# A change to a kernel

A Trainium2 kernel in raw Bass. Each change is traced through the code before it is run; then its result is given, and at the end why.

## The inputs

From the reference program:

~~~python
kernel_name = 'mk_flamingo_gated_d2_seqx_r8_b63ef2'
~~~

The reference program's inputs, by name, type and shape:

~~~text
x: float32 [8, 256, 256]
ctx_2048: float32 [8, 64, 256]
g_xattn: float32 [2]
g_ffn: float32 [2]
L0_xattn_Wq: float32 [256, 256]
L0_xattn_Wg: float32 [256, 256]
L0_xattn_bg: float32 [256]
L0_xattn_Wkv: float32 [512, 256]
L0_xattn_Wo: float32 [256, 256]
L0_ffn_router_w: float32 [8, 256]
L0_ffn_w_gate: float32 [8, 256, 176]
L0_ffn_w_up: float32 [8, 256, 176]
L0_ffn_w_down: float32 [8, 176, 256]
L0_ffn_sw_gate: float32 [256, 704]
L0_ffn_sw_up: float32 [256, 704]
L0_ffn_sw_down: float32 [704, 256]
L0_ffn_shared_gate_w: float32 [256]
L1_xattn_Wq: float32 [256, 256]
L1_xattn_bq: float32 [256]
L1_xattn_Wkv: float32 [256, 512]
L1_xattn_bkv: float32 [512]
L1_xattn_Wp: float32 [256, 256]
L1_xattn_bp: float32 [256]
L1_ffn_router_w: float32 [16, 256]
L1_ffn_gate_w: float32 [16, 176, 256]
L1_ffn_up_w: float32 [16, 176, 256]
L1_ffn_down_w: float32 [16, 256, 176]
L1_ffn_shared_gate_w: float32 [704, 256]
L1_ffn_shared_up_w: float32 [704, 256]
L1_ffn_shared_down_w: float32 [256, 704]
L1_ffn_se_gate_w: float32 [1, 256]
~~~

## The kernel

This version passes the check below. Parts that the changes do not touch are left out, as marked.

~~~python
from contextlib import ExitStack
import concourse.bass as bass
from concourse import mybir
F32 = mybir.dt.float32
F16 = mybir.dt.float16
I32 = mybir.dt.int32
U32 = mybir.dt.uint32
ACT = mybir.ActivationFunctionType
ALU = mybir.AluOpType
AX = mybir.AxisListType.X
P = 128
D = 256
C = D // P
HEADS, HD = 16, 16
MAGIC = 1.5 * 2.0 ** 23
SW = 256.0
FRAC = 1.0 / (255.0 * 128.0)
# ... lines 18 to 23 left out
def gated_flamingo(nc, a, out):
    T = a["x"].shape[0]
    NT = T // P
    CTX = a["ctxT"].shape[1]
# ... lines 28 to 32 left out
    EG = 2 * EI
# ... lines 34 to 39 left out
    E = (a["gu0"].shape[0], a["gu1"].shape[0])
    TOPK = (2, 4)
    NG = tuple(((T * TOPK[l] + E[l] * (P - 1)) // P + 1) // 2 for l in range(2))
    NS = tuple(2 * n for n in NG)
# ... lines 44 to 47 left out
    with ExitStack() as ctx:
        def sb(name, shape, dt=F32):
            return ctx.enter_context(nc.sbuf_tensor("sb_" + name, shape, dt))
        def sem(name):
            return ctx.enter_context(nc.semaphore(name))
        PS = ctx.enter_context(nc.psum_tensor("PS", [P, 8, 512], F32))
        x_sb = sb("x_sb", [P, NT, D])
        idf = sb("idf", [P, P])
        idh = sb("idh", [P, P], F16)
        ones_h = sb("ones_h", [P, P], F16)
        tri = sb("tri", [P, P], F16)
        headmask = sb("headmask", [P, P])
        lower = sb("lower", [P, 16, 16])
        IO = P + 16
        io = sb("io", [P, IO], F16)
        rid = sb("rid", [P, NT])
# ... lines 64 to 70 stand in the diff
        region = sb("region", [P, EXP_COLS], F16)
        reg32 = region[:, :].bitcast(F32)
        half = EXP_COLS // 2
# ... lines 74 to 77 left out
        sgu = sb("sgu", [P, 2, C, SG], F16)
        sdn = sb("sdn", [P, 2, SFULL + 1, D], F16)
        stg = sb("stg", [P, 4, 2 * EG])
        xnT = sb("xnT", [P, 2, C, T], F16)
# ... lines 82 to 88 stand in the diff
        svw = sb("svw", [P, C])
        brow = sb("brow", [1, 3, 2, D], F16)
        BQ, BK, BP = range(3)
# ... lines 92 to 95 left out
        tgw = sb("tgw", [P, 4])
# ... lines 97 to 102 left out
        wkh = sb("wkh", [P, 8, 512], F16)
# ... lines 104 to 107 left out
        bgh = lg[0:1, :, :].rearrange("p t e -> p (t e)")[:, 0:D].bitcast(F16).rearrange("p (h n) -> p h n", h=2)
# ... lines 109 to 111 left out
        selm = sb("selm", [P, NT + 1, 16], F16)
# ... lines 113 to 130 left out
        hi_done = sem("hi_done"); lo_done = sem("lo_done")
# ... lines 132 to 152 left out
        def at_least(eng, s, base, n):
            if isinstance(base, int) and base + n <= 0:
                return
            assert isinstance(base, int) or n > 0, "a wait on a register's value has to be positive"
            if isinstance(s, Count):
                s, n = s.sem, n + s.start
            if isinstance(base, int):
                if base + n > 0:
                    eng.wait_ge(s, base + n)
            else:
                eng.wait_ge(s, base + n)
# ... lines 164 to 170 left out
        w1v = w1f.rearrange("p (c n) -> p c n", c=C)
# ... lines 172 to 198 left out
        def mm3(out_, lhs, rhs, more=False, begun=False):
            for c in range(C):
                for n, (i, j) in enumerate(HL):
                    last = nc.tensor.matmul(out_, lhs(i, c), rhs(j, c), start=(c == 0 and n == 0 and not begun),
                                            stop=(c == C - 1 and n == 2 and not more))
            return last
        def bias_row(out_, row):
            for h in range(2):
                last = nc.tensor.matmul(out_, ones_h[0:1, :], row[0:1, h, :], start=False, stop=(h == 1))
            return last
# ... lines 209 to 247 left out
        e_h = both("e_h", NG[0])
# ... lines 249 to 252 left out
        e_y = both("e_y", NG[0])
# ... lines 254 to 310 left out
        def route_act(act, l):
            act.wait_ge(rstd_ready, 2 + 2 * l)
            at_least(act, r_nm[l], 0, 1)
            for j in range(NT // 2 + 1):
                if j < NT // 2:
                    t = 2 * j
                    nc.scalar.activation(xnf[:, t, :], x_sb[:, t, :], ACT.Identity, bias=nmr[:, t:t + 1],
                                         scale=rstd[:, t:t + 1]).then_inc(r_xn[l].sem, 1)
                if j >= 1:
                    at_least(act, r_xT[l], 0, j)
                    nc.scalar.activation(xnT[:, 0, :, (j - 1) * TB:j * TB],
                                         PS[:, (j - 1) % 2, :].rearrange("p (c n) -> p c n", c=C), ACT.Copy).then_inc(r_xh[l].sem, 1)
        def softmax_act(act, l):
            at_least(act, r_shift[l], 0, 1)
            nc.scalar.activation(ex[:, :, 0:E[l]], ex[:, :, 0:E[l]], ACT.Exp)
            nc.scalar.activation(sm[:, 1, :], lg[:, :, E[l]], ACT.Exp, scale=-1.0).then_inc(r_exp[l].sem, 1)
        def route_dve(dve, l):
# ... lines 328 to 331 left out
            def normalise(t):
                nc.vector.tensor_scalar(xnf[:, t, :], x_sb[:, t, :], mv[:, t, 0:1], rstd[:, t:t + 1],
                                        ALU.subtract, ALU.mult).then_inc(r_xd[l].sem, 1)
            normalise(1)
            for j in range(NT // 2 + 1):
                if j + 1 < NT // 2:
                    normalise(2 * j + 3)
                if j < NT // 2:
                    at_least(dve, r_xh[l], 0, j + 1)
                    nc.vector.tensor_tensor(xnT[:, 1, :, j * TB:(j + 1) * TB], PS[:, j % 2, :].rearrange("p (c n) -> p c n", c=C),
                                            xnT[:, 0, :, j * TB:(j + 1) * TB], ALU.subtract).then_inc(r_xl[l].sem, 1)
                if j >= 1:
                    at_least(dve, r_lg[l], 0, j)
                    nc.vector.tensor_scalar(lg[:, 2 * j - 2:2 * j, 0:n + 1],
                                            PS[:, 2 + (j - 1) % 2, 0:2 * (n + 1)].rearrange("p (i e) -> p i e", i=2),
                                            1 / SW, None, ALU.mult).then_inc(r_lgc[l].sem, 1)
        def choose_dve(dve, l, k):
# ... lines 349 to 356 left out
            if k == 0:
                nc.vector.tensor_tensor(ex[:, :, 0:n], src, bc(sm[:, 0, :], n), ALU.subtract).then_inc(r_shift[l].sem, 1)
# ... lines 359 to 486 left out
        def table_dma(sp, l):
            for j in range(NT // 2):
                at_least(sp, r_xn[l], 0, j + 1)
                at_least(sp, r_xd[l], 0, j + 1)
                sp.dma_start(token_rows(xw[l], 2 * j, 2, slice(0, D)), xnf[:, 2 * j:2 * j + 2, :]).then_inc(stored[l].sem, 16)
# ... lines 492 to 498 left out
        def combine_dma(sp, l):
# ... lines 500 to 508 left out
            for t in range(NT):
                if t + CR < NT:
                    load(t + CR)
                if l == 1:
                    at_least(sp, c_used[l], 0, t + 1)
                    sp.dma_start(out.rearrange("(t p) d -> t p d", p=P)[t], x_sb[:, t, :]).then_inc(out_done, 16)
# ... lines 515 to 540 left out
        def ffn_pe(pe, l):
# ... lines 542 to 587 left out
            def group(base, s):
                u = s % 2
                if inside(base, s, 0, NG[l] - 1):
                    transposes(base, s + 1)
                if inside(base, s, 0, NG[l]):
                    e = experts(base, s)
                    at_least(pe, e_xl[l], base, s + 1)
                    for n in range(2):
                        last = mm3(PS[:, 2 * u + n, 0:EG], lambda i, c: wkh[:, 2 * u + i, (2 * n + c) * P:(2 * n + c + 1) * P],
# ... lines 597 to 599 left out
                if inside(base, s, 1, NG[l] + 1):
                    at_least(pe, e_h[l], base, s)
                    for n in range(2):
                        for c in range(C):
                            last = nc.tensor.transpose(PS[0:EC, 6, (2 * n + c) * P:(2 * n + c + 1) * P],
                                                       wk1[:, 3 - u, n * EI + c * EC:n * EI + (c + 1) * EC], idf[:, :])
                    last.then_inc(e_hT[l].sem, 1)
                if inside(base, s, 2, NG[l] + 2):
                    e = experts(base, s - 2)
                    at_least(pe, e_y[l], base, s - 2)
                    for n in range(2):
                        last = mm3(PS[:, 7, n * D:(n + 1) * D],
                                   lambda i, c: wkh[0:EC, 4 + 2 * u + i, (2 * n + c) * P:(2 * n + c + 1) * P],
                                   lambda h, c: DN[l][:, bass.ds(e[n], 1), h, c, :].rearrange("p o n -> p (o n)"))
                    last.then_inc(e_d[l].sem, 1)
            transposes(0, 0)
# ... lines 616 to 621 stand in the diff
                u, r = s % 2, (P if s % KSH < SFULL else SREM)
                at_least(act, s_gu[l], 0, s + 1)
                at_least(act, s_h[l], 0, s - 1)
                nc.scalar.activation(wk1[0:r, u, :], PS[0:r, 2 * u, :], ACT.Silu, scale=1 / SW).then_inc(s_silu[l].sem, 1)
            def shared_high(s):
# ... lines 627 to 629 left out
                nc.scalar.activation(wkh[0:r, s % HR, :], wk1[0:r, 2 + u, :], ACT.Copy).then_inc(s_hh[l].sem, 1)
# ... lines 631 to 637 left out
            def high_x(base, s):
                at_least(act, e_xT[l], base, s + 1)
                nc.scalar.activation(wkh[:, 2 * (s % 2), :], PS[:, 4 + s % 2, :], ACT.Copy).then_inc(e_xh[l].sem, 1)
            def group(base, s):
                u = s % 2
                if inside(base, s, 0, NG[l] - 1):
                    high_x(base, s + 1)
                if inside(base, s, 0, NG[l]):
                    at_least(act, e_gu[l], base, s + 1)
                    at_least(act, e_h[l], base, s - 1)
                    nc.scalar.activation(wk1[:, u, 0:EG].rearrange("p (n i) -> p n i", n=2), PS[:, 2 * u:2 * u + 2, 0:EI],
                                         ACT.Silu, scale=1 / SW).then_inc(e_silu[l].sem, 1)
                if inside(base, s, 1, NG[l] + 1):
                    at_least(act, e_hT[l], base, s)
                    nc.scalar.activation(wkh[0:EC, 6 - 2 * u, :], PS[0:EC, 6, :], ACT.Copy).then_inc(e_hh[l].sem, 1)
            at_least(act, s_d[l], 0, NSH)
# ... lines 654 to 659 stand in the diff
            def shared_out(b):
                at_least(dve, s_d[l], 0, (b + 1) * KSH)
                dve.drain()
                for i in range(4):
                    t = 4 * b + i
                    last = nc.vector.scalar_tensor_tensor(x_sb[:, t, :], PS[:, 4 + i // 2, i % 2 * D:(i % 2 + 1) * D],
                                                          sgate[:, t:t + 1], x_sb[:, t, :], ALU.mult, ALU.add)
                last.then_inc(s_accr[l].sem, 1)
            def combine(t):
# ... lines 669 to 673 left out
                for k in range(2):
                    dve.drain()
                    last = nc.vector.scalar_tensor_tensor(x_sb[:, t, :], y[:, k, :], tga[:, l:l + 1],
                                                          x_sb[:, t, :], ALU.mult, ALU.add)
                last.then_inc(c_used[l].sem, 1)
            def shared_product(s):
# ... lines 680 to 685 left out
                nc.vector.scalar_tensor_tensor(wk1[0:r, 2 + u, :], up, 1 / SW, wk1[0:r, u, :],
                                               ALU.mult, ALU.mult).then_inc(s_h[l].sem, 1)
            def shared_low(s):
# ... lines 689 to 691 left out
                nc.vector.tensor_tensor(wkh[0:r, HR + s % HR, :], wk1[0:r, 2 + u, :], wkh[0:r, s % HR, :],
                                        ALU.subtract).then_inc(s_hl[l].sem, 1)
# ... lines 694 to 701 left out
            def low_x(base, s):
                at_least(dve, e_xh[l], base, s + 1)
                nc.vector.tensor_tensor(wkh[:, 2 * (s % 2) + 1, :], PS[:, 4 + s % 2, :], wkh[:, 2 * (s % 2), :],
                                        ALU.subtract).then_inc(e_xl[l].sem, 1)
# ... lines 706 to 711 left out
            def group(base, s):
                u = s % 2
                if inside(base, s, 0, NG[l] - 1):
                    low_x(base, s + 1)
                if inside(base, s, 0, NG[l]):
# ... lines 717 to 721 left out
                    last.then_inc(e_h[l].sem, 1)
                if inside(base, s, 1, NG[l] + 1):
                    at_least(dve, e_hh[l], base, s)
                    nc.vector.tensor_tensor(wkh[0:EC, 7 - 2 * u, :], PS[0:EC, 6, :], wkh[0:EC, 6 - 2 * u, :],
                                            ALU.subtract).then_inc(e_hl[l].sem, 1)
                if inside(base, s, 2, NG[l] + 2):
                    at_least(dve, e_d[l], base, s - 1)
                    at_least(dve, e_st[l][u], base * 16, 32 * ((s - 2) // 2))
                    nc.vector.tensor_copy(yb[u], PS[:, 7, :]).then_inc(e_y[l].sem, 1)
# ... lines 731 to 736 stand in the diff
                    stats(*range(t - 3, t + 1))
            if l == 0:
# ... lines 739 to 741 left out
        p_k = sem("p_k"); p_kq = sem("p_kq"); p_kT = sem("p_kT"); p_kd = sem("p_kd")
        q_xn = sem("q_xn"); q_xT = sem("q_xT"); q_xh = sem("q_xh"); q_xl = sem("q_xl"); q_ps = sem("q_ps")
        q_frac = sem("q_frac"); q_int = sem("q_int"); q_T = sem("q_T"); q_ready = sem("q_ready")
        h_qk = sem("h_qk"); h_max = sem("h_max"); h_exp = sem("h_exp"); h_int = sem("h_int"); h_pT = sem("h_pT")
        h_pc_act = sem("h_pc_act"); h_pc_dve = sem("h_pc_dve"); h_pv = sem("h_pv")
# ... lines 747 to 753 stand in the diff
            return n // PAIRS * len(ON_ACT) + sum(1 for p in ON_ACT if p < n % PAIRS)
        def wait_copied(eng, n):
# ... lines 756 to 761 left out
        o_n = xn32[:, 3 * D:4 * D]
        q_hl = xn32[:, 4 * D:5 * D].bitcast(F16).rearrange("p (h n) -> p h n", h=2)
        o_hl = xn32[:, 5 * D:6 * D].bitcast(F16).rearrange("p (h n) -> p h n", h=2)
        q_i = xn32[:, 6 * D:8 * D].bitcast(F16).rearrange("p (h i d) -> p h i d", i=4, d=HD)
        q_ic = xn32[:, 6 * D:8 * D].bitcast(F16)
# ... lines 767 to 770 left out
        q_iT = [xnf[:, 12 + 2 * u:14 + 2 * u, :].rearrange("p t d -> p (t d)").bitcast(F16)
                .rearrange("p (g n) -> p g n", n=P) for u in range(2)]
        h_e = [wk1[:, 0:2], wk1[:, 2:4], xnf[:, 8:12, :].rearrange("p t d -> p (t d)").rearrange("p (h k) -> p h k", h=2),
               wkh[:, 0:4].rearrange("p a b -> p (a b)").bitcast(F32).rearrange("p (h k) -> p h k", h=2)]
        NE = len(h_e)
        h_p = [e.bitcast(F16)[:, :, ::2] for e in h_e]
        h_T = [wkh[:, 4 + 2 * u:6 + 2 * u].rearrange("p a b -> p (a b)") for u in range(2)]
        k_rows = [wkh[:, 2 * t:2 * t + 2].rearrange("p a b -> p (a b)") for t in range(KT)]
# ... lines 779 to 785 stand in the diff
        v_rows = [wk1[:, m, 0:CTX // 2].bitcast(F16) for m in range(C)]
        vf = [xnf[:, 8 + 2 * m:10 + 2 * m, :].rearrange("p r d -> p (r d)") for m in range(C)]
# ... lines 788 to 791 left out
                    last = nc.tensor.transpose(v_bank[:, m, t], v_rows[m][:, t * P:(t + 1) * P], idh[:, :])
            last.then_inc(p_vT, 1)
# ... lines 794 to 800 stand in the diff
            act.wait_ge(p_vT, 1)
            for l in range(2):
                act.wait_ge(zeroed[l], 16)
            for m in range(C):
                nc.scalar.activation(Vi[:, :, m * P:(m + 1) * P], v_bank[:, m], ACT.Copy)
        def values_dve_scales(dve):
            dve.wait_ge(p_v, 1)
            for m in range(C):
                nc.vector.tensor_scalar(vf[m], PS[:, 6 + m, :], 1 / SW, bv[:, m:m + 1], ALU.mult, ALU.add)
# ... lines 810 to 815 left out
            nc.vector.tensor_scalar(svw[:, :], sv[:, :], SW * 128.0, None, ALU.mult).then_inc(p_sv, 1)
# ... lines 817 to 823 left out
                last = nc.vector.tensor_scalar(v_rows[m], vf[m], -MAGIC, None, ALU.add)
            last.then_inc(p_vq, 1)
# ... lines 826 to 837 stand in the diff
        def keys_pe_transposes(pe):
            for t in range(KT):
                pe.wait_ge(p_kq, t // 2 + 1)
                if t >= 2:
                    pe.wait_ge(p_kd, t - 1)
                for g in range(PAIRS):
                    last = nc.tensor.transpose(PS[:, 4 + t % 2, :].bitcast(F16)[:, g * P:(g + 1) * P],
                                               k_rows[t][:, g * P:(g + 1) * P], idh[:, :])
                last.then_inc(p_kT, 1)
# ... lines 847 to 864 stand in the diff
            nc.vector.reciprocal(r_, s_)
            dve.drain()
            nc.vector.tensor_scalar(r_, r_, 1.0 / SW, None, ALU.mult)
            dve.drain()
            nc.vector.tensor_tensor(ki, k_ps, bc(r_, HD), ALU.mult)
            dve.drain()
            k2 = wk1[:, j, :]
            nc.vector.tensor_scalar(k2, k2, MAGIC, -MAGIC, ALU.add, ALU.add)
            dve.drain()
            nc.vector.tensor_tensor(ki, ki, bc(s_, HD), ALU.mult)
            dve.drain()
            kk = wkh[:, 4 * j:4 * j + 4, :].rearrange("p (t a) (b i d) -> p t (a b) i d", t=2, i=4, d=HD)
            for i in range(2):
                nc.vector.tensor_copy(kk[:, :, :, i, :], ki)
            dve.drain()
            nc.vector.tensor_tensor(kk[:, :, :, 2, :], ki, kk[:, :, :, 0, :], ALU.subtract).then_inc(p_kq, 1)
        def attn1_pe(pe):
            def queries(t):
                at_least(pe, q_xn, 0, t + 1)
                at_least(pe, q_ready, 0, t)
                for c in range(C):
                    last = nc.tensor.transpose(PS[:, 7, c * P:(c + 1) * P], q_row[:, c * P:(c + 1) * P], idf[:, :])
                last.then_inc(q_xT, 1)
# ... lines 888 to 898 stand in the diff
                last.then_inc(q_T, 1)
            def logits(s):
                t, pair, u = s // PAIRS, s % PAIRS, s % 2
                if pair == 0:
                    at_least(pe, q_ready, 0, t + 1)
# ... lines 904 to 910 stand in the diff
                u = s % 2
                at_least(pe, h_int, 0, s + 1)
                wait_copied(pe, s - 1)
                bank = PS[:, 4 + u, :].bitcast(F16)
# ... lines 915 to 919 left out
            def weighted(s):
                u, pair = s % 2, s % PAIRS
                wait_copied(pe, s + 1)
                if pair == 0:
                    at_least(pe, o_norm, 0, s // PAIRS)
                for h in range(2):
                    head = 2 * pair + h
                    for k in range(KT):
                        last = nc.tensor.matmul(PS[:, 6, D + head * HD:D + (head + 1) * HD],
                                                h_T[u][:, (h * KT + k) * P:(h * KT + k + 1) * P],
                                                Vi[:, k, head * HD:(head + 1) * HD], start=(k == 0), stop=(k == KT - 1))
# ... lines 931 to 953 stand in the diff
                t, pair = s // PAIRS, s % PAIRS
                if s + 1 < NQ:
                    logits(s + 1)
                if 1 <= s < NQ + 1:
# ... lines 958 to 972 stand in the diff
            def queries(t):
                at_least(act, q_xT, 0, t + 1)
                at_least(act, q_ps, 0, t)
                nc.scalar.activation(q_hl[:, 0, :], PS[:, 7, 0:D], ACT.Copy).then_inc(q_xh, 1)
            def query_copies(t):
                at_least(act, q_T, 0, t + 1)
                at_least(act, h_qk, 0, (t - 1) * PAIRS)
                nc.scalar.activation(q_iT[t % 2].rearrange("p g n -> p (g n)"), PS[:, 7, :].bitcast(F16),
                                     ACT.Copy).then_inc(q_ready, 1)
            def exponentials(s):
                u, pair, v = s % 2, s % PAIRS, (s // PAIRS) % 2
                at_least(act, h_max, 0, s + 1)
                at_least(act, h_pT, 0, s + 1 - NE)
                for h in range(2):
                    head = 2 * pair + h
                    nc.scalar.activation(h_e[s % NE][:, h, :], PS[:, 2 * u + h, :], ACT.Exp, bias=h_nb[u][:, h:h + 1],
                                         accum_out=o_sum[v][:, head:head + 1]).then_inc(h_exp, 1)
            def copies(s):
                at_least(act, h_pT, 0, s + 1)
                at_least(act, h_pv, 0, s - 1)
                nc.scalar.activation(h_T[s % 2], PS[:, 4 + s % 2, :].bitcast(F16), ACT.Copy, bias=-RB).then_inc(h_pc_act, 1)
# ... lines 994 to 1004 stand in the diff
                if s < NQ:
# ... lines 1006 to 1017 stand in the diff
                at_least(dve, q_xh, 0, t + 1)
                at_least(dve, q_ps, 0, t)
                nc.vector.tensor_tensor(q_hl[:, 1, :], PS[:, 7, 0:D], q_hl[:, 0, :], ALU.subtract).then_inc(q_xl, 1)
            q_ps4 = PS[:, 7, 0:D].rearrange("p (h d) -> p h d", d=HD)
            def query_scales(t):
                at_least(dve, q_ps, 0, t + 1)
                at_least(dve, q_int, 0, t - 1)
                nc.vector.tensor_reduce(q_s[t % 2], q_ps4, AX, ALU.max, apply_absolute_value=True)
            def query_fractions(t):
                v = t % 2
                dve.drain()
                nc.vector.tensor_scalar(q_s[v], q_s[v], 0.25 / SW / 127.0, 1e-8, ALU.mult, ALU.max)
                dve.drain()
                nc.vector.reciprocal(small[:, 0], q_s[v])
                dve.drain()
                at_least(dve, q_int, 0, t)
                nc.vector.tensor_tensor(q_t.rearrange("p (h d) -> p h d", d=HD), q_ps4, bc(small[:, 0], HD),
                                        ALU.mult).then_inc(q_frac, 1)
# ... lines 1036 to 1040 left out
            def copies(s):
                at_least(dve, h_pT, 0, s + 1)
                at_least(dve, h_pv, 0, s - 1)
                nc.vector.tensor_scalar(h_T[s % 2], PS[:, 4 + s % 2, :].bitcast(F16), -RB, None, ALU.add).then_inc(h_pc_dve, 1)
            def normalised(t):
                at_least(dve, h_pv, 0, (t + 1) * PAIRS)
# ... lines 1047 to 1049 left out
                nc.vector.tensor_tensor(o_n.rearrange("p (h d) -> p h d", d=HD),
                                        PS[:, 6, D:2 * D].rearrange("p (h d) -> p h d", d=HD), bc(small[:, 1], HD),
                                        ALU.mult).then_inc(o_norm, 1)
# ... lines 1053 to 1098 stand in the diff
        gu1 = [(P, a["gu1"][e].rearrange("(c p) n -> p c n", c=C), GU[1][:, e, 0], GU[1][:, e, 1]) for e in range(E[1])]
        GU_EARLY = half // (4 * EG)
        items += gu1[:GU_EARLY]
        items += [(EC, a["dn1"][e].rearrange("(c p) n -> p c n", c=2), DN[1][:, e, 0], DN[1][:, e, 1]) for e in range(E[1])]
        items += gu1[GU_EARLY:]
# ... lines 1104 to 1118 left out
        EARLY_LOADS = GU_EARLY + 3
# ... lines 1120 to 1129 left out
        def split_part(pl, n, part):
# ... lines 1131 to 1141 left out
            else:
                pl.drain()
                nc.gpsimd.tensor_tensor(lo, w, hi, ALU.subtract).then_inc(stg_split[n % 4], 1)
# ... lines 1145 to 1148 left out
        def split_items(pl, first, end):
            for n in range(first, end):
                if n < GU_EARLY:
                    load_item(pl, n + 3)
                for part in range(3):
                    split_part(pl, n, part)
        @block.sync
        def _(sp):
            sp.dma_start(ctxf.rearrange("p (c n) -> p c n", c=C),
                         a["ctxT"].rearrange("(c p) n -> p c n", c=C)).then_inc(ld_ctx, 16)
            sp.dma_start(w0f.rearrange("p (c n) -> p c n", c=C),
                         a["wa0"].rearrange("(c p) n -> p c n", c=C)).then_inc(ld_w0, 16)
            sp.dma_start(x_sb[:, :, :], a["x"].rearrange("(t p) d -> p t d", p=P)).then_inc(ld_x, 16)
# ... lines 1162 to 1167 left out
            sp.dma_start(w1f.rearrange("p (c n) -> p c n", c=C),
                         a["wa1"].rearrange("(c p) n -> p c n", c=C)).then_inc(ld_w1, 16)
# ... lines 1170 to 1202 left out
        def split_on_pool(pl, slot, seen, cols, hi, lo, rows=P):
# ... lines 1204 to 1208 left out
            return nc.gpsimd.tensor_tensor(lo, w, hi, ALU.subtract).then_inc(stg_split[slot], 1)
# ... lines 1210 to 1230 left out
        BEFORE_KEYS = GU_EARLY + 2
        def attn1_pool(pl):
            def queries(t):
                at_least(pl, q_xT, 0, t)
                nc.gpsimd.tensor_scalar(q_row, x_sb[:, t, :], rstd[:, t:t + 1], nmr[:, t:t + 1],
                                        ALU.mult, ALU.add).then_inc(q_xn, 1)
            def query_integers(t):
                q3 = q_t.rearrange("p (h d) -> p h d", d=HD)
                at_least(pl, q_frac, 0, t + 1)
                nc.gpsimd.tensor_scalar(q_t, q_t, 0.25 / SW, MAGIC, ALU.mult, ALU.add)
                pl.drain()
                nc.gpsimd.tensor_scalar(q_t, q_t, 1.0, -MAGIC, ALU.mult, ALU.add)
                pl.drain()
                nc.gpsimd.tensor_tensor(q3, q3, bc(q_s[t % 2], HD), ALU.mult)
                pl.drain()
                at_least(pl, q_T, 0, t)
                for i in (0, 2):
                    nc.gpsimd.tensor_scalar(q_i[:, :, i, :], q3, 1.0, 0.0, ALU.mult, ALU.add)
                pl.drain()
                nc.gpsimd.tensor_tensor(q_i[:, :, 1, :], q3, q_i[:, :, 0, :], ALU.subtract).then_inc(q_int, 1)
            def integers(s):
                at_least(pl, h_exp, 0, 2 * (s + 1))
# ... lines 1253 to 1272 stand in the diff
            nc.gpsimd.memset(mhalf[:, :], -0.5)
            nc.gpsimd.memset(idf[:, :], 0.0)
# ... lines 1275 to 1278 left out
            whole = xnf[:, NT - 1, :].bitcast(I32)
# ... lines 1280 to 1285 left out
            nc.gpsimd.affine_select(out=idf[:, :], in_=idf[:, :], compare_op=ALU.not_equal, fill=1.0, base=0,
# ... lines 1287 to 1289 left out
            hm = headmask[:, :].rearrange("p (b d) -> p b d", d=HD)
            nc.gpsimd.affine_select(out=hm, in_=hm, compare_op=ALU.is_ge, fill=0.0, base=0,
                                    pattern=[[-HD, P // HD], [0, HD]], channel_multiplier=1)
# ... lines 1293 to 1300 left out
            nc.gpsimd.affine_select(out=hm, in_=hm, compare_op=ALU.is_ge, fill=0.0, base=HD - 1,
                                    pattern=[[HD, P // HD], [0, HD]], channel_multiplier=-1)
            nc.gpsimd.tensor_copy(idh[:, :], idf[:, :])
            pl.drain().then_inc(const_ready, 1)
            pl.wait_ge(ld_small, 112)
            nc.gpsimd.tensor_scalar(bg[:, :], bg[:, :], SW, 0.0, ALU.mult, ALU.add)
            nc.gpsimd.tensor_scalar(brow32, brow32, SW, 0.0, ALU.mult, ALU.add)
            pl.drain()
            nc.gpsimd.tensor_copy(bgh[:, 0, :], bg[:, :])
            nc.gpsimd.tensor_copy(brow[:, :, 0, :], brow32)
            pl.drain()
            nc.gpsimd.tensor_tensor(bgh[:, 1, :], bg[:, :], bgh[:, 0, :], ALU.subtract)
            nc.gpsimd.tensor_tensor(brow[:, :, 1, :], brow32, brow[:, :, 0, :], ALU.subtract)
# ... lines 1314 to 1317 left out
            inverse_deviation(0)
            split_layer0(pl)
# ... lines 1320 to 1325 stand in the diff
            ffn_pool(pl, 1)
        @block.scalar
        def _(act):
            act.wait_ge(ld_ctx, 16)
            nc.scalar.activation(ctxT[:, 0].rearrange("p c n -> p (c n)"), ctxf, ACT.Copy).then_inc(hi_done, 1)
            act.wait_ge(ld_w0, 16)
            for cols in W0_PARTS:
# ... lines 1333 to 1339 stand in the diff
                act.wait_ge(ld_small, 112)
                nc.scalar.activation(tg[:, :], g4[:, :], ACT.Tanh).then_inc(tg_ready, 1)
            for t in range(KT + 1):
                u = t % 2
                if t < KT:
# ... lines 1345 to 1347 left out
                    nc.scalar.activation(wk1[:, 2 * u, 0:D], PS[:, u, 0:D], ACT.Exp, scale=1 / SW)
                    nc.scalar.activation(wk1[:, 2 * u, D:2 * D], PS[:, u, 0:D], ACT.Relu, scale=1 / SW)
                    nc.scalar.activation(wkh[:, 2 * u, 0:D], PS[:, u, D:2 * D], ACT.Copy, scale=1 / SW).then_inc(kv_parts, 1)
                    act.wait_ge(kv_k, t + 1)
                    nc.scalar.activation(wkh[:, 2 * u + 1, 0:D], wk1[:, 2 * u + 1, 0:D], ACT.Copy).then_inc(kv_kh, 1)
                if t == 0:
                    high_w1()
                for b in (2 * t - 2, 2 * t - 1) if t >= 1 else ():
                    act.wait_ge(sum_f, b + 1)
                    nc.scalar.activation(KV[:, 0, b].rearrange("p m k e -> p (m k e)"), la_t[b % 2],
                                         ACT.Copy).then_inc(sum_hi, 1)
# ... lines 1359 to 1371 left out
            def high_x(base, s):
                at_least(act, a_xT, base, s + 1)
                nc.scalar.activation(la_x[s % 2][0], PS[:, 0, :], ACT.Copy).then_inc(a_xh, 1)
            def batch(s):
# ... lines 1376 to 1379 left out
                if 3 <= s < NB + 3:
                    at_least(act, a_ogT, 0, s - 2)
                    at_least(act, a_out, 0, s - 3)
                    nc.scalar.activation(la_oh, PS[:, 5, :], ACT.Copy).then_inc(a_ogh, 1)
                if s < NB:
# ... lines 1385 to 1389 left out
                    nc.scalar.activation(la_t[s % 2], PS[:, 2, :], ACT.Tanh, scale=0.5 / SW).then_inc(a_act, 1)
                    at_least(act, a_phi, 0, s + 1)
                    at_least(act, a_nd, 0, s)
                    nc.scalar.activation(la_ph, la_phi, ACT.Copy).then_inc(a_phih, 1)
# ... lines 1394 to 1409 left out
        def _(dve):
            dve.wait_ge(hi_done, 1)
            nc.vector.tensor_tensor(ctxT[:, 1].rearrange("p c n -> p (c n)"), ctxf,
                                    ctxT[:, 0].rearrange("p c n -> p (c n)"), ALU.subtract).then_inc(lo_done, 1)
            for n, cols in enumerate(W0_PARTS):
                dve.wait_ge(hi_done, n + 2)
                nc.vector.scalar_tensor_tensor(wa0[:, 1, :, cols], w0v[:, :, cols], SW, wa0[:, 0, :, cols],
# ... lines 1417 to 1423 stand in the diff
                    nc.vector.scalar_tensor_tensor(rw[l][:, 1].rearrange("p c n -> p (c n)"), rwf[l], SW,
                                                   rw[l][:, 0].rearrange("p c n -> p (c n)"), ALU.mult, ALU.subtract)
                dve.wait_ge(tg_ready, 1)
                nc.vector.tensor_scalar(tgw[:, :], tg[:, :], 1 / SW, None, ALU.mult)
                dve.drain()
                nc.vector.tensor_scalar(tga[:, :], tgw[:, 2:4], 1 / HW, None, ALU.mult)
                nc.vector.tensor_scalar(tg[:, 0:1], tgw[:, 0:1], 0.5, None, ALU.mult)
            dve.wait_ge(const_ready, 2)
            def keys_halves(t):
# ... lines 1433 to 1436 left out
                nc.vector.scalar_tensor_tensor(wkh[:, 2 * u, D:2 * D], PS[:, u, D:2 * D], 1 / SW, wkh[:, 2 * u, 0:D],
                                               ALU.mult, ALU.subtract)
                dve.wait_ge(kv_kh, t + 1)
                nc.vector.tensor_tensor(wkh[:, 2 * u + 1, D:2 * D], wk1[:, 2 * u + 1, 0:D], wkh[:, 2 * u + 1, 0:D],
                                        ALU.subtract).then_inc(kv_kl, 1)
            def sums(t):
                dve.drain()
                dve.wait_ge(sum_ps, t + 1)
                pair = (2 * t, 2 * t + 1)
                for b in pair:
# ... lines 1447 to 1469 left out
            def low_x(base, s):
                at_least(dve, a_xh, base, s + 1)
                nc.vector.tensor_tensor(la_x[s % 2][1], PS[:, 0, :], la_x[s % 2][0], ALU.subtract).then_inc(a_xl, 1)
            def batch(s):
# ... lines 1474 to 1477 left out
                if 3 <= s < NB + 3:
                    at_least(dve, a_ogh, 0, s - 2)
                    nc.vector.tensor_tensor(la_ol, PS[:, 5, :], la_oh, ALU.subtract).then_inc(a_ogl, 1)
# ... lines 1481 to 1508 left out
                if s < NB:
                    at_least(dve, a_phih, 0, s + 1)
                    at_least(dve, a_nd, 0, s)
                    nc.vector.tensor_tensor(la_pl, la_phi, la_ph, ALU.subtract).then_inc(a_phil, 1)
# ... lines 1513 to 1663 left out
~~~

## The check

Each version is built for the chip and then run in the instruction-level simulator with its race detector on. The run must end, and the outputs must be finite and agree with the reference within bounds. A version can fail by a data race, a semaphore race, a deadlock, NaN or inf, wrong values, a read of memory that it has not written, or a refusal by the build. The simulator fills memory that was never written with NaN and refuses most reads of bytes that still belong to an earlier tile.

## Change 1, to the kernel above

~~~diff
--- before.py
+++ after.py
@@ -64,7 +64,8 @@
         pio = sb("pio", [P, 1])
         mhalf = sb("mhalf", [P, NT])
         wa0 = sb("wa0", [P, 2, C, 5 * D], F16)
-        wa1 = sb("wa1", [P, 2, C, 4 * D], F16)
+        wqp = sb("wqp", [P, 2, C, 2 * D], F16)
+        wkv = sb("wkv", [P, 2, C, 2 * D], F16)
         rw = [sb(f"rw{l}", [P, 2, C, E[l] + 1], F16) for l in range(2)]
         ctxT = sb("ctxT_hl", [P, 2, C, CTX], F16)
         EXP_COLS = 16 * (2 * C * EG + 2 * 2 * D)
@@ -82,7 +83,7 @@
         KV = xnT[:, :, :, :].rearrange("p h c t -> p h (c t)").rearrange(
             "p h (b m k e) -> p h b m k e", b=NB, m=C, k=2)
         xnf = sb("xnf", [P, NT, D])
-        kT = xnf[:, 0:8, :].rearrange("p t d -> p (t d)").bitcast(F16).rearrange("p (g k) -> p g k", k=CTX)
+        kT = [w[:, :, :, :].rearrange("p h c n -> p (h c n)").rearrange("p (g k) -> p g k", k=CTX) for w in (ctxT, wkv)]
         Vi = sb("Vi", [P, KT, D], F16)
         zero = Vi[:, :, :].rearrange("p t d -> p (t d)").bitcast(F32)
         sv = sb("sv", [P, C])
@@ -616,6 +617,10 @@
             steps(pe, NG[l] + 2, XR, XR, 3, group)
             pe.drain().then_inc(experts_used, 1)
             if l == 0:
+                at_least(pe, e_h[0], 0, NG[0])
+                at_least(pe, e_y[0], 0, NG[0])
+                keys_pe_products(pe)
+                keys_pe_transposes(pe)
                 meet(pe, 3)
         def ffn_act(act, l):
             def shared_silu(s):
@@ -654,6 +659,7 @@
             high_x(0, 0)
             steps(act, NG[l] + 1, 2, 4, 2, group)
             if l == 0:
+                keys_act(act)
                 meet(act, 3)
         def ffn_dve(dve, l):
             n_ = E[l]
@@ -731,6 +737,9 @@
             dve.drain()
             low_x(0, 0)
             steps(dve, NG[l] + 2, XR, XR, 3, group)
+            if l == 0:
+                for j in range(2):
+                    keys_dve(dve, j)
             for t in range(NT):
                 combine(t)
                 if l == 0 and t % 4 == 3:
@@ -747,7 +756,7 @@
         o_norm = sem("o_norm"); o_T = sem("o_T"); o_hi = sem("o_hi"); o_lo = sem("o_lo"); o_y = sem("o_y"); o_x = sem("o_x")
         PAIRS = HEADS // 2
         NQ = NT * PAIRS
-        STEPS = (NT + 1) * PAIRS + 2
+        STEPS = (NT + 1) * PAIRS + 1
         RB, RB_BITS = 1024.0, float(0x6400)
         ON_ACT = (1,)
         def act_copies(n):
@@ -779,7 +788,7 @@
         def values_pe_products(pe):
             pe.wait_ge(lo_done, 5)
             for m in range(C):
-                last = mm3(PS[:, 6 + m, :], lambda i, c: wa1[:, i, c, 2 * D + m * P:2 * D + (m + 1) * P],
+                last = mm3(PS[:, 6 + m, :], lambda i, c: wkv[:, i, c, D + m * P:D + (m + 1) * P],
                            lambda j, c: ctxT[:, j, c, :])
             last.then_inc(p_v, 1)
         v_bank = PS[:, 7, :].bitcast(F16).rearrange("p (m t n) -> p m t n", m=C, t=KT)
@@ -794,7 +803,7 @@
         def values_act_weights(act):
             act.wait_ge(p_sv, 1)
             for c in range(C):
-                last = nc.scalar.activation(wa1[:, 0, c, 3 * D:4 * D], w1v[:, c, 3 * D:4 * D], ACT.Copy,
+                last = nc.scalar.activation(wqp[:, 0, c, D:2 * D], w1v[:, c, 3 * D:4 * D], ACT.Copy,
                                             scale=svw[:, c:c + 1])
             last.then_inc(p_wh, 1)
         def values_act_copies(act):
@@ -826,12 +835,12 @@
         def values_dve_weights(dve):
             dve.wait_ge(p_wh, 1)
             for c in range(C):
-                nc.vector.scalar_tensor_tensor(wa1[:, 1, c, 3 * D:4 * D], w1v[:, c, 3 * D:4 * D], svw[:, c:c + 1],
-                                               wa1[:, 0, c, 3 * D:4 * D], ALU.mult, ALU.subtract)
+                nc.vector.scalar_tensor_tensor(wqp[:, 1, c, D:2 * D], w1v[:, c, 3 * D:4 * D], svw[:, c:c + 1],
+                                               wqp[:, 0, c, D:2 * D], ALU.mult, ALU.subtract)
         def keys_pe_products(pe):
             for t in range(KT):
                 mm3(PS[:, t, 0:D], lambda i, c: ctxT[:, i, c, t * P:(t + 1) * P],
-                    lambda j, c: wa1[:, j, c, D:2 * D], more=True)
+                    lambda j, c: wkv[:, j, c, 0:D], more=True)
                 last = bias_row(PS[:, t, 0:D], brow[:, BK])
                 if t % 2 == 1:
                     last.then_inc(p_k, 1)
@@ -847,18 +856,22 @@
         def keys_act(act):
             for t in range(KT):
                 act.wait_ge(p_kT, t + 1)
-                nc.scalar.activation(kT[:, :, t * P:(t + 1) * P],
-                                     PS[:, 4 + t % 2, :].bitcast(F16).rearrange("p (g n) -> p g n", n=P),
-                                     ACT.Copy).then_inc(p_kd, 1)
+                for i in range(2):
+                    last = nc.scalar.activation(kT[i][:, :, t * P:(t + 1) * P],
+                                                PS[:, 4 + t % 2, i * 256:(i + 1) * 256].bitcast(F16)
+                                                .rearrange("p (g n) -> p g n", n=P), ACT.Copy)
+                last.then_inc(p_kd, 1)
         def keys_dve(dve, j):
             def by_head(ap):
                 return ap.rearrange("p t (h d) -> p t h d", d=HD)
+            dve.drain()
             dve.wait_ge(p_k, j + 1)
-            dve.drain()
             ki = by_head(wk1[:, j, :].rearrange("p (t n) -> p t n", t=2))
             k_ps = by_head(PS[:, 2 * j:2 * j + 2, 0:D])
             s_, r_ = sm[:, 8:10, :], sm[:, 10:12, :]
             nc.vector.tensor_reduce(s_, k_ps, AX, ALU.max, apply_absolute_value=True)
+            if j == 0:
+                nc.vector.memset(wkh[:, :, :].rearrange("p a (b i d) -> p (a b) i d", i=4, d=HD)[:, :, 3, :], 0.0)
             dve.drain()
             nc.vector.tensor_scalar(s_, s_, 1.0 / SW / 127.0, 1e-8, ALU.mult, ALU.max)
             dve.drain()
@@ -888,11 +901,10 @@
             def query_products(t):
                 at_least(pe, q_xl, 0, t + 1)
                 mm3(PS[:, 7, 0:D], lambda i, c: q_hl[:, i, c * P:(c + 1) * P],
-                    lambda j, c: wa1[:, j, c, 0:D], more=True)
+                    lambda j, c: wqp[:, j, c, 0:D], more=True)
                 bias_row(PS[:, 7, 0:D], brow[:, BQ]).then_inc(q_ps, 1)
             def query_transposes(t):
                 at_least(pe, q_int, 0, t + 1)
-                at_least(pe, o_x, 0, t - 2)
                 for g in range(PAIRS):
                     last = nc.tensor.transpose(PS[:, 7, :].bitcast(F16)[:, g * P:(g + 1) * P],
                                                q_ic[:, g * P:(g + 1) * P], idh[:, :])
@@ -904,7 +916,7 @@
                 for h in range(2):
                     at_least(pe, h_exp, 0, 2 * (s - 2) + h + 1)
                     r = slice(64 * h, 64 * h + 64)
-                    last = nc.tensor.matmul(PS[:, 2 * u + h, :], q_iT[t % 2][r, pair, :], kT[r, pair, :],
+                    last = nc.tensor.matmul(PS[:, 2 * u + h, :], q_iT[t % 2][r, pair, :], kT[pair // 4][r, pair % 4, :],
                                             start=True, stop=True)
                 last.then_inc(h_qk, 1)
             def values(s):
@@ -931,23 +943,18 @@
                 last.then_inc(h_pv, 1)
             def output_transposes(t):
                 at_least(pe, o_norm, 0, t + 1)
-                at_least(pe, q_frac, 0, min(t + 4, NT))
-                at_least(pe, q_ready, 0, min(t + 3, NT))
+                at_least(pe, o_x, 0, t)
                 for c in range(C):
-                    last = nc.tensor.transpose(PS[:, 7, c * P:(c + 1) * P], o_n[:, c * P:(c + 1) * P], idf[:, :])
+                    last = nc.tensor.transpose(PS[:, 6, c * P:(c + 1) * P], o_n[:, c * P:(c + 1) * P], idf[:, :])
                 last.then_inc(o_T, 1)
             def project(t):
                 at_least(pe, o_lo, 0, t + 1)
-                mm3(PS[:, 7, 0:D], lambda i, c: o_hl[:, i, c * P:(c + 1) * P],
-                    lambda j, c: wa1[:, j, c, 3 * D:4 * D], more=True)
-                bias_row(PS[:, 7, 0:D], brow[:, BP]).then_inc(o_y, 1)
-            keys_pe_products(pe)
+                mm3(PS[:, 6, 0:D], lambda i, c: o_hl[:, i, c * P:(c + 1) * P],
+                    lambda j, c: wqp[:, j, c, D:2 * D], more=True)
+                bias_row(PS[:, 6, 0:D], brow[:, BP]).then_inc(o_y, 1)
             queries(0)
             query_products(0)
-            keys_pe_transposes(pe)
             query_transposes(0)
-            queries(1)
-            query_products(1)
             meet(pe, 4)
             logits(0)
             for s in range(STEPS):
@@ -958,15 +965,15 @@
                     values(s - 1)
                 if 3 <= s < NQ + 3:
                     weighted(s - 3)
+                if pair == 0 and t + 1 < NT:
+                    queries(t + 1)
                 if pair == 1 and t + 1 < NT:
+                    query_products(t + 1)
+                if pair == 4 and 1 <= t <= NT:
+                    output_transposes(t - 1)
+                if pair == 5 and t + 1 < NT:
                     query_transposes(t + 1)
-                if pair == 2 and t + 2 < NT:
-                    queries(t + 2)
-                if pair == 3 and t + 2 < NT:
-                    query_products(t + 2)
                 if pair == 6 and 1 <= t <= NT:
-                    output_transposes(t - 1)
-                if pair == 7 and 1 <= t <= NT:
                     project(t - 1)
             meet(pe, 5)
         def attn1_act(act):
@@ -994,11 +1001,9 @@
             def output_high(t):
                 at_least(act, o_T, 0, t + 1)
                 at_least(act, o_y, 0, t)
-                nc.scalar.activation(o_hl[:, 0, :], PS[:, 7, 0:D], ACT.Copy, scale=FRAC).then_inc(o_hi, 1)
+                nc.scalar.activation(o_hl[:, 0, :], PS[:, 6, 0:D], ACT.Copy, scale=FRAC).then_inc(o_hi, 1)
             queries(0)
-            keys_act(act)
             query_copies(0)
-            queries(1)
             meet(act, 4)
             for s in range(STEPS):
                 t, pair = s // PAIRS, s % PAIRS
@@ -1006,12 +1011,12 @@
                     exponentials(s)
                 if 2 <= s < NQ + 2 and (s - 2) % PAIRS in ON_ACT:
                     copies(s - 2)
-                if pair == 1 and t + 1 < NT:
+                if pair == 0 and t + 1 < NT:
+                    queries(t + 1)
+                if pair == 4 and 1 <= t <= NT:
+                    output_high(t - 1)
+                if pair == 5 and t + 1 < NT:
                     query_copies(t + 1)
-                if pair == 2 and t + 2 < NT:
-                    queries(t + 2)
-                if pair == 6 and 1 <= t <= NT:
-                    output_high(t - 1)
             meet(act, 5)
         def attn1_dve(dve):
             def queries_low(t):
@@ -1053,46 +1058,39 @@
             def output_low(t):
                 at_least(dve, o_hi, 0, t + 1)
                 at_least(dve, o_y, 0, t)
-                nc.vector.scalar_tensor_tensor(o_hl[:, 1, :], PS[:, 7, 0:D], FRAC, o_hl[:, 0, :],
+                nc.vector.scalar_tensor_tensor(o_hl[:, 1, :], PS[:, 6, 0:D], FRAC, o_hl[:, 0, :],
                                                ALU.mult, ALU.subtract).then_inc(o_lo, 1)
             def update(t):
                 at_least(dve, o_y, 0, t + 1)
-                nc.vector.scalar_tensor_tensor(x_sb[:, t, :], PS[:, 7, 0:D], tgw[:, 1:2], x_sb[:, t, :],
+                nc.vector.scalar_tensor_tensor(x_sb[:, t, :], PS[:, 6, 0:D], tgw[:, 1:2], x_sb[:, t, :],
                                                ALU.mult, ALU.add).then_inc(o_x, 1)
             dve.wait_ge(rstd_ready, 3)
             nc.vector.scalar_tensor_tensor(nmr[:, :], mv[:, :, 0], -1.0, rstd[:, :], ALU.mult, ALU.mult)\
                 .then_inc(nm_ready, 1)
-            nc.vector.memset(wkh[:, :, :].rearrange("p a (b i d) -> p (a b) i d", i=4, d=HD)[:, :, 3, :], 0.0)
             nc.vector.memset(q_i[:, :, 3, :], 0.0)
-            keys_dve(dve, 0)
             queries_low(0)
-            keys_dve(dve, 1)
-            for t in range(2):
-                if t == 1:
-                    queries_low(1)
-                query_scales(t)
-                query_fractions(t)
+            query_scales(0)
+            query_fractions(0)
             meet(dve, 4)
             for s in range(STEPS):
                 t, pair = s // PAIRS, s % PAIRS
+                if pair == 1 and t + 1 < NT:
+                    queries_low(t + 1)
                 if s < NQ:
                     maxima(s)
                 if 2 <= s < NQ + 2 and (s - 2) % PAIRS not in ON_ACT:
                     copies(s - 2)
                 if pair == 0 and 2 <= t < NT + 2:
-                    update(t - 2)
-                if pair == 1 and 2 <= t < NT + 2:
                     stats(t - 2)
+                if pair == 2 and t + 1 < NT:
+                    query_scales(t + 1)
+                    query_fractions(t + 1)
                 if pair == 3 and 1 <= t <= NT:
                     normalised(t - 1)
-                if pair == 3 and t + 2 < NT:
-                    queries_low(t + 2)
-                if pair == 4 and t + 2 < NT:
-                    query_scales(t + 2)
-                if pair == 5 and t + 2 < NT:
-                    query_fractions(t + 2)
+                if pair == 5 and 1 <= t <= NT:
+                    output_low(t - 1)
                 if pair == 7 and 1 <= t <= NT:
-                    output_low(t - 1)
+                    update(t - 1)
             stats_end(3)
             meet(dve, 5)
         items = []
@@ -1253,20 +1251,18 @@
                 nc.gpsimd.tensor_scalar(h_e[s % NE], h_e[s % NE], 255.0, MAGIC + RB_BITS, ALU.mult, ALU.add).then_inc(h_int, 1)
             pl.wait_ge(nm_ready, 2)
             queries(0)
-            split_items(pl, GU_EARLY, BEFORE_KEYS)
             query_integers(0)
             queries(1)
-            query_integers(1)
             for s in range(NQ):
                 t, pair = s // PAIRS, s % PAIRS
                 integers(s)
                 n = BEFORE_KEYS + s // 4
                 if n < len(items) and s % 4 < 3:
                     split_part(pl, n, s % 4)
-                if pair == 0 and t + 2 < NT:
+                if pair == 2 and t + 1 < NT:
+                    query_integers(t + 1)
+                if pair == 7 and t + 2 < NT:
                     queries(t + 2)
-                if pair == 6 and t + 2 < NT:
-                    query_integers(t + 2)
         @block.gpsimd
         def _(pl):
             nc.gpsimd.memset(zero[:, :], 0.0).then_inc(const_ready, 1)
@@ -1320,6 +1316,7 @@
             inverse_deviation(1)
             split_experts0(pl, E[0] - 2, E[0])
             ffn_pool(pl, 0)
+            split_items(pl, GU_EARLY, BEFORE_KEYS)
             inverse_deviation(2)
             attn1_pool(pl)
             inverse_deviation(3)
@@ -1333,7 +1330,8 @@
                 nc.scalar.activation(wa0[:, 0, :, cols], w0v[:, :, cols], ACT.Copy, scale=SW).then_inc(hi_done, 1)
             def high_w1():
                 act.wait_ge(ld_w1, 16)
-                nc.scalar.activation(wa1[:, 0, :, 0:3 * D], w1v[:, :, 0:3 * D], ACT.Copy, scale=SW).then_inc(hi_done, 1)
+                nc.scalar.activation(wqp[:, 0, :, 0:D], w1v[:, :, 0:D], ACT.Copy, scale=SW)
+                nc.scalar.activation(wkv[:, 0, :, :], w1v[:, :, D:3 * D], ACT.Copy, scale=SW).then_inc(hi_done, 1)
                 act.wait_ge(ld_rw, 32)
                 for l in range(2):
                     nc.scalar.activation(rw[l][:, 0].rearrange("p c n -> p (c n)"), rwf[l], ACT.Copy, scale=SW).then_inc(hi_done, 1)
@@ -1417,7 +1415,9 @@
                                                ALU.mult, ALU.subtract).then_inc(lo_done, 1)
             def low_w1():
                 dve.wait_ge(hi_done, 5)
-                nc.vector.scalar_tensor_tensor(wa1[:, 1, :, 0:3 * D], w1v[:, :, 0:3 * D], SW, wa1[:, 0, :, 0:3 * D],
+                nc.vector.scalar_tensor_tensor(wqp[:, 1, :, 0:D], w1v[:, :, 0:D], SW, wqp[:, 0, :, 0:D],
+                                               ALU.mult, ALU.subtract)
+                nc.vector.scalar_tensor_tensor(wkv[:, 1, :, :], w1v[:, :, D:3 * D], SW, wkv[:, 0, :, :],
                                                ALU.mult, ALU.subtract).then_inc(lo_done, 1)
                 dve.wait_ge(hi_done, 7)
                 for l in range(2):
~~~

### Trace

1. The hunks in order.
 - `wa1` becomes `wqp` (q and projection) and `wkv` (k and v).
 - `kT` moves from `xnf` to a list of two views, over `ctxT` and `wkv`.
 - `ffn_pe`, `ffn_act` and `ffn_dve` for l == 0 gain the keys work: banks 0-3, banks 4-5, `wk1`, `wkh`, `sm`, and the semaphores p_k, p_kq, p_kT, p_kd.
 - STEPS drops by one.
 - The value and weight operands are renamed.
 - `keys_act` makes two copies per tile. `keys_dve` takes over the `wkh` memset.
 - `query_transposes` loses its o_x wait. `logits` indexes `kT[pair // 4]`.
 - `output_transposes`, `project`, `output_high`, `output_low` and `update` move from bank 7 to bank 6, columns 0:D.
 - The attn1 schedules on PE, ACT, DVE and Pool are reordered.
 - `split_items` moves before `inverse_deviation(2)`.
 - `high_w1` and `low_w1` become two instructions each.

2. Shapes. `"p (g k) -> p g k", k=CTX` over `ctxT` gives 2*C = 4 groups. `wkv` has 2*2*512 = 2048 halves, which is 4 groups at CTX = 512 (one logits bank holds 512 keys). `pair // 4` is 0 or 1 and `pair % 4` is 0 to 3. In `keys_act` a half bank of 256 fp32 columns is 512 fp16, or four groups of 128. These match.

3. Are all weight bytes written before use? `wqp[:, :, :, 0:D]` comes from w1v columns 0:D, and `wkv` from D:3D. K is `wkv[..., 0:D]`, and V is `wkv[..., D + m * P:]`, formerly 2D. The projection half is written with scale `svw`. Only the second ACT write increments hi_done. The Trainium skill's PSUM page says the ScalarE queue is strict FIFO, so the first write is ahead of it, and the total of hi_done stays the same. DVE likewise increments lo_done after its second instruction.

4. Does `kT[0]` overwrite `ctxT` too early? `keys_act` waits `p_kT`, which follows all `keys_pe_products(pe)` matmuls on PE, and matmuls complete in program order. The same wait covers `wkv`. Where `values_pe_products` is called is left out.

5. Banks at the keys. PE waits `at_least(pe, e_h[0], 0, NG[0])`, so the last gate/up products have been read from banks 0-3. The e_y wait covers bank 7. DVE enters the keys after its last `e_y`, which waited for e_d and hence for PE's reads of `wkh`. The index-3 memset of `wkh` is before a drain and before p_kq. The ring that `y` uses is in lines left out, so its aliasing cannot be judged.

6. Query pipeline in bank 7, tile t (t = 1, steps 8-15).
 - PE pair 0: `queries(2)` waits q_ready 2, so the previous copy out is done.
 - Pair 1: `query_products(2)` waits q_xl 3, which follows q_xh.
 - Pair 5: `query_transposes(2)` waits q_int 3, which follows q_frac, the last reader of the projected query.
 - ACT `query_copies(2)` at pair 5 gives q_ready 3. PE needs it for `logits(16)` at step 15.
 Bank 7 is now fully ordered, and the removed o_x wait is not needed there.

7. Deadlock? DVE pair 1 `queries_low` needs q_xh from ACT pair 0, which needs q_xT from PE pair 0. DVE pair 2 needs q_ps from PE pair 1. Pool pair 2 needs q_frac. Pool `queries(t+2)` at pair 7 needs q_xT t+2, given at PE pair 0. For output, DVE pair 3 gives o_norm, PE pair 4 o_T, ACT pair 4 o_hi, DVE pair 5 o_lo, PE pair 6 o_y, DVE pair 7 o_x. No edge runs backwards. The last tile: `update(NT - 1)` at step 8*NT+7, `stats(NT - 1)` at 8*NT+8, the last step of STEPS = 8*(NT+1)+1. It closes.

8. Bank 6. `weighted` writes `PS[:, 6, D + head * HD: ...]`, and the output path uses `PS[:, 6, 0:D]`. The bytes are disjoint. Do the has_written bits suffer? Each weighted head is start to stop contiguously on PE, and `project` is contiguous through `bias_row`. No group is open across another's start, so the sums are right.

9. Can PE write bank 6 while ACT or DVE reads it? Take t = 1. At PE step 12 (pair 4), `weighted(9)` is issued, then `output_transposes(0)`, which raises o_T to 1. ACT then runs `output_high(0)`, reading `PS[:, 6, 0:D]` on all partitions.
 PE step 13 issues, before any output call:
 - `logits(14)`, waiting h_exp up to 2*12+2 = 26. `exponentials(12)` meets it, and it stands before `output_high(0)` in ACT's step 12.
 - `values(12)`, waiting h_int 13 and copies through 10.
 - `weighted(10)`, waiting `wait_copied(pe, 11)`. By its use the wait asks for copies 0 to 10. ACT's share includes `copies(9)`, at step 11, and DVE's includes `copies(10)`, at step 12. Its body is partly left out, but these copies all precede the readers.
 `weighted(10)` has pair = 2, so its o_norm wait is not taken. Neither o_hi nor o_lo is waited for until `project(0)` at step 14.

10. So `weighted(10)` writes bank 6 with nothing behind `output_high(0)` or `output_low(0)`. The same happens after `project(0)`: o_y lets DVE read bank 6 in `update(0)` at its step 15. PE step 15 issues `weighted(12)`, whose waits involve copies through 12 (DVE step 14), not o_x. The o_x wait comes only in `output_transposes(1)`, at step 20.
 Does disjointness of columns save it? The Trainium skill's PSUM page says a TensorE write and a ScalarE or VectorE read in one bank and quadrant at once raise PSUM_COLLISION, disjoint columns included. The pair overlaps on all four quadrants. In the old code bank 6 had only `weighted` and `normalised`, ordered by h_pv and o_norm.

11. Pool. `split_items(pl, GU_EARLY, BEFORE_KEYS)` now runs before the nm_ready wait that followed meet 3. Its order against PE's layer 0 expert reads rests on `experts_used` waits that are left out. It stays undecided.

12. Weighing. Shapes, key hand-over, bank 7 and the wait graph hold. The one printed fault is in bank 6: `weighted` against `output_high`, `output_low` and `update`, unordered in every tile from t = 1. Values would be right byte for byte, so it shows only if the check orders by bank. The check counts a PSUM bank conflict as a race. The forecast is a PSUM bank conflict, with a pass possible if only bytes are compared.

Verdict before the run: it fails with a data race (chance of passing: 37 in 100).

### Result

The version failed with a data race.

~~~text
PsumBankConflict: PSUM bank conflict (core 0): Activation READ(PS) and the earlier PE WRITE(PS) both use PSUM bank 6, partitions 0-31, and nothing orders them: the earlier instruction is PE instruction #2403 and engine Activation is only synchronized with PE instructions through #2385.
Prior Instruction I-10408 :  PE Matmult out=[dt.float32@PS_set+3408:[[4096, 128], [1, 16]]] in=[dt.float16@sb_Vi_set+848:[[1024, 128], [1, 16]], dt.float16@sb_wkh_set+2944:[[4096, 128], [1, 128]]] start_tensor_calc=False stop_tensor_calc=True tile_size=(128, 128) tile_position=(0, 0)  update:S[h_pv]++1
Current Instruction I-2573 : ACT Activation wait:S[o_T]>=1 out=[dt.float16@sb_xnT_set+2560:[[8192, 128], [1, 256]]] in=[dt.float32@PS_set+3072:[[4096, 128], [1, 256]], 0, 0.000030637254901960784, 0] func=ActivationFunctionType.Copy  update:S[o_hi]++1
~~~

## Trying a fix

Steps 9 and 10 found this. PE #2403, at `PS_set+3408` (bank 6, head 5), is the last matmul of `weighted(10)`; the ACT read waiting `o_T` is `output_high(0)`, synchronized through #2385. `weighted` must wait for `o_lo` at pair 2 and, for `update`, `o_x` at pair 4.

~~~diff
--- before.py
+++ after.py
@@ -935,4 +935,8 @@
                 if pair == 0:
                     at_least(pe, o_norm, 0, s // PAIRS)
+                if pair == 2:
+                    at_least(pe, o_lo, 0, s // PAIRS)
+                if pair == 4:
+                    at_least(pe, o_x, 0, s // PAIRS)
                 for h in range(2):
                     head = 2 * pair + h
~~~

`o_lo` follows both readers of the transposes and `o_x` follows the reader of the projection, so each next bank 6 write is ordered. The new risk is a deadlock. At PE steps 13 and 15 the awaited DVE calls need only logits, `values` and `weighted` issued a step earlier, so the graph closes. Tile 0 waits for nothing. A later fault beyond step 12, or in left-out lines, could still show; a pass is likely. Chance of passing: 87 in 100.

The patched version passed the check.

The run confirms that the two waits remove the conflict and that the graph closes under the check; the patched version was not run on a chip. It is a cure. It gives up the overlap of `weighted` with the bank 6 readers. The `o_x` wait was not tested alone. "need only logits, `values` and `weighted`" is false: `output_low` also waits `o_hi`, and `update` waits `o_y`. PE has already issued what both need by then, so the conclusion stands, but it also rests on the body of `maxima`, which is left out.

## Why change 1 failed

The deciding rule is in the message and in the Trainium skill's PSUM page: two engines on one bank and quadrant need an order, and disjoint columns do not help. Before the change the output path was in bank 7, apart from `weighted`. There `output_transposes` waited `q_frac` and `q_ready`, and `at_least(pe, o_x, 0, t - 2)` kept `update` ahead of the next query transposes. Overlap on a chip would raise `PSUM_COLLISION` and can corrupt the read; the failing version was not run there.

The trace in hindsight. The forecast was right, and steps 9 and 10 decided it.

Step 12's "Values would be right byte for byte" fails on a chip, where colliding readers mostly get wrong data.

The result settles that bytes alone are not what is compared. Step 10's "In the old code bank 6 had only `weighted` and `normalised`" holds only for the attention loop: the values products and the expert transposes use bank 6 in other phases.

Steps 5 and 11 rested on left-out lines. The patched version keeps the key hand-over and the moved `split_items` as the change made them, and its run reported nothing there. The unordered `update(0)` of step 10 comes after the point where the failing run stopped; in the patched version the `o_x` wait at pair 4 orders it.

To carry over. When an output path moves into a PSUM bank that another PE stream still writes, check every ScalarE and VectorE access to that bank against the PE writes to the same bank and quadrants issued before the next wait that orders PE after that access, whatever the columns.
